# A change to a kernel

A Trainium2 kernel in raw Bass. Each change is traced through the code before it is run; then its result is given, and at the end why.

## The inputs

From the reference program:

~~~python
kernel_name = 'mk_macaron_d1_jaxref_r8_f4b648'
~~~

The reference program's inputs, by name, type and shape:

~~~text
L0_attn_x: float32 [4, 1024, 128]
L0_attn_wq: float32 [128, 128]
L0_attn_wk: float32 [128, 128]
L0_attn_wv: float32 [128, 256]
L0_attn_wg: float32 [128, 256]
L0_attn_wo: float32 [256, 128]
L0_ffn_w_freq_real: float32 [128, 128]
L0_ffn_w_freq_imag: float32 [128, 128]
L0_ffn_bias: float32 [128]
~~~

## The kernel

This version passes the check below. Lines that stand in the diff are not repeated here, as marked.

~~~python
import numpy as np
import concourse.bass as bass
from concourse import mybir
from contextlib import ExitStack
BATCHES, SEQ, D = 4, 1024, 128
HEADS, KEY, VAL = 8, 16, 32
PAIRS = HEADS // 2
CHUNK = 128
CHUNKS = SEQ // CHUNK
TILES = BATCHES * CHUNKS
QK = 2 * HEADS * KEY
VW = HEADS * VAL
VA = VAL + 1
LN_EPS = 1e-5
RMS_EPS = 1e-5
STEP = BATCHES
DEPTH = 5
COS_M, SIN_M, NEG_SIN_M, COS_C, CENTRE, IDENT, CAUSAL, BLOCK, PARITY = (
    slice(0, 128), slice(128, 256), slice(256, 384), slice(384, 512), slice(512, 640),
    slice(640, 768), slice(768, 896), slice(896, 896 + HEADS * VA),
    slice(896 + HEADS * VA, 898 + HEADS * VA))
CONST_A = 512
CONST_W = 898 + HEADS * VA
W_RE, W_IM, W_QKVG, W_O, W_BIAS = (
    slice(0, 128), slice(128, 256), slice(256, 256 + QK + 2 * VW),
    slice(1024, 1280), slice(1280, 1408))
WEIGHT_W = 1408
WARM = 26
# ... lines 29 to 41 stand in the diff
            return ctx.enter_context(nc.semaphore(name))
        cst = sb("cst", [128, CONST_W])
        wts = sb("wts", [128, WEIGHT_W])
        rope_t = sb("rope_t", [128, CHUNKS, 2, QK])
        floor_t = sb("floor_t", [128, CHUNKS, HEADS])
# ... lines 47 to 53 stand in the diff
        neg_half = sb("neg_half", [128, HEADS])
        x_in_t = sb("x_in_t", [128, STEP, 2 * D])
        xb = sb("xb", [128, 2, D])
        x1 = sb("x1", [128, STEP, D])
        x2 = sb("x2", [128, 2, D])
        xb2 = sb("xb2", [128, 2, D])
        x1t = sb("x1t", [128, CHUNK])
        x2t = sb("x2t", [128, CHUNK])
        bn = [sb(f"bn{n}", [128, 6]) for n in range(3)]
        mv = [sb(f"mv{n}", [128, 2]) for n in range(3)]
        ve = [sb(f"ve{n}", [128, 2, 1]) for n in range(3)]
        rs = [sb(f"rs{n}", [128, 2, 1]) for n in range(3)]
        term = sb("term", [128, 2, 2, QK])
# ... lines 67 to 74 stand in the diff
        osq = sb("osq", [128, HEADS, VAL])
        ssq = sb("ssq", [128, HEADS])
        ms = sb("ms", [128, HEADS])
        den = sb("den", [128, HEADS])
        w8 = sb("w8", [128, HEADS])
        rstd = sb("rstd", [128, HEADS, 1])
        og = sb("og", [128, 2, HEADS, VAL])
# ... lines 82 to 95 stand in the diff
        s_wffn, s_fourier, s_warm = sem("ffn_weights_in"), sem("fourier_in"), sem("warm_ready")
        s_rope = sem("rope_in")
        s_x = [sem(f"x_in{n}") for n in range(STEP)]
        s_setup_pe, s_setup_act, s_setup_pool = sem("setup_pe"), sem("setup_act"), sem("setup_pool")
        s_setup_dve = sem("setup_dve")
        s_dve_held, s_pe_held = sem("dve_held"), sem("pe_held")
# ... lines 102 to 116 stand in the diff
        s_ve = [sem(f"var_eps{n}") for n in range(3)]
        s_rs = [sem(f"rstd_norm{n}") for n in range(3)]
        def ge(eng, s, value):
            if not isinstance(value, int) or value > 0:
                eng.wait_ge(s, value)
        def upto(t):
            return min(t + 1, TILES) if isinstance(t, int) else t + 1
        def run(eng, slot):
            for s in range(2 * STEP):
                slot(s // STEP, s % STEP, lambda lag: 0 <= s - lag < TILES)
            with eng.Fori(2, CHUNKS) as i:
                for u in range(STEP):
                    slot(i, u, lambda lag: True)
            for s in range(TILES, TILES + DEPTH):
                slot(s // STEP, s % STEP, lambda lag: 0 <= s - lag < TILES)
        def tiles(i, u):
            return [i * STEP + u - lag for lag in range(DEPTH + 1)]
        def chunk_of(i, n):
            return i + n // BATCHES
        block = ctx.enter_context(nc.Block())
        @block.sync
        def _(sp):
            sp.dma_start(cst[:, 0:CONST_A], consts[:, 0:CONST_A]).then_inc(s_fourier, 16)
            for n in range(STEP):
                sp.dma_start(x_in_t[:, n, :], xin[n, :, :]).then_inc(s_x[n], 16)
            sp.dma_start(rope_t[:, 0, :, :],
                         rope[0, :, :].rearrange("p (s n) -> p s n", s=2)).then_inc(s_rope, 16)
            sp.dma_start(floor_t[:, :, :], floor).then_inc(s_floor, 16)
            def slot(i, u, tables, loads, stores):
                _, a, _, _, _, e = tiles(i, u)
                if tables and u == 0:
                    c = chunk_of(i, 0)
                    sp.wait_ge(s_rope, c * 16 + 16)
                    sp.dma_start(rope_t[:, bass.ds(c + 1, 1), :, :],
                                 rope[bass.ds(c + 1, 1), :, :].rearrange("o p (s n) -> p o s n", s=2)
                                 ).then_inc(s_rope, 16)
                if loads:
                    sp.wait_ge(s_bn[0], a + 1)
                    sp.wait_ge(s_xb, a + 1)
                    sp.wait_ge(s_f1, a + 1)
                    at = (u - 1) % STEP
                    sp.dma_start(x_in_t[:, at, :],
                                 xin[bass.ds(a + STEP, 1), :, :].rearrange("o p n -> (o p) n")
                                 ).then_inc(s_x[at], 16)
                if stores:
                    par = (u - 5) % 2
                    sp.wait_ge(s_res, e + 1)
                    sp.dma_start(out[bass.ds(e, 1), :, :].rearrange("o p n -> (o p) n"),
                                 res[:, par, :]).then_inc(s_out[par], 16)
            for s in range(2 * STEP):
                slot(s // STEP, s % STEP, True, s >= 1, s >= DEPTH)
            with sp.Fori(2, CHUNKS - 1) as i:
                for u in range(STEP):
                    slot(i, u, True, True, True)
            for s in range(TILES - STEP, TILES + DEPTH):
                slot(s // STEP, s % STEP, False, s - 1 + STEP < TILES, True)
            for n in range(2):
                sp.wait_ge(s_out[n], 16 * (TILES // 2))
        @block.gpsimd
        def _(pool):
            nc.gpsimd.memset(neg_half[:], -0.5)
            nc.gpsimd.memset(state[:], 0.0)
            nc.gpsimd.memset(v_aug[:, :, :, VAL:VA], 1.0).then_inc(s_setup_pool, 1)
            pool.wait_ge(s_wts, 16)
            nc.gpsimd.tensor_scalar(half_bias[:], wts[:, W_BIAS], 0.5, None,
                                    ALU.mult).then_inc(s_setup_pool, 1)
            pool.wait_ge(s_setup_pool, 2)
            def root(n, t, par):
                pool.wait_ge(s_ve[n], t + 1)
                nc.gpsimd.tensor_tensor(rs[n][:, par, :], ve[n][:, par, :], neg_half[:, 0:1],
                                        ALU.pow).then_inc(s_rs[n], 1)
            def slot(i, u, on):
                p, a, b, c, d, e = tiles(i, u)
                if on(4):
                    ge(pool, s_y, d)
                    pool.wait_ge(s_w8, d + 1)
                    nc.gpsimd.tensor_tensor(rstd[:, :, 0], w8[:], neg_half[:],
                                            ALU.pow).then_inc(s_rstd, 1)
                if on(5):
                    par = (u - 5) % 2
                    ge(pool, s_res, e - 1)
                    root(2, e, par)
                    pool.wait_ge(s_x2, e + 1)
                    nc.gpsimd.tensor_tensor(xb2[:, par, :], x2[:, par, :], half_bias[:],
                                            ALU.add).then_inc(s_xb2, 1)
                if on(2):
                    par = (u - 2) % 2
                    pool.wait_ge(s_term, b + 1)
                    ge(pool, s_st_ps, b - 1)
                    nc.gpsimd.tensor_tensor(qk[:, par, :], term[:, par, 0, :],
                                            term[:, par, 1, :], ALU.add).then_inc(s_qk, 1)
                if on(0):
                    ge(pool, s_x1, p - 1)
                    root(0, p, u % 2)
                    pool.wait_ge(s_x[u % STEP], chunk_of(i, u) * 16 + 16)
                    nc.gpsimd.tensor_tensor(xb[:, u % 2, :], x_in_t[:, u % STEP, 0:D],
                                            half_bias[:], ALU.add).then_inc(s_xb, 1)
                if on(1):
                    ge(pool, s_sg, a - 1)
                    root(1, a, (u - 1) % 2)
                if on(3):
                    pool.wait_ge(s_dst, c + 1)
                    pool.wait_ge(s_o, c + 1)
                    bt = (u - 3) % BATCHES
                    nc.gpsimd.tensor_tensor(state[:, bt, :], state[:, bt, :], d_state[:],
                                            ALU.add).then_inc(s_st, 1)
            run(pool, slot)
        @block.scalar
        def _(act):
            act.dma_start(wts[:, 0:256], weights[:, 0:256]).then_inc(s_wffn, 16)
# ... lines 227 to 240 stand in the diff
                if on(2):
                    act.wait_ge(s_x1t_ps, b + 1)
# ... lines 243 to 251 stand in the diff
                    act.wait_ge(s_rs[1], b + 1)
                    ge(act, s_st_ps, b - 1)
                    nc.scalar.activation(v_aug[:, par, :, 0:VAL],
# ... lines 255 to 271 stand in the diff
                    nc.scalar.activation(osq[:], o_v[:, :, 0:VAL], ACT.Square)
                    nc.scalar.activation(ssq[:], o_v[:, :, VAL], ACT.Square,
                                         scale=RMS_EPS ** 0.5).then_inc(s_osq, 1)
                if on(2):
                    par = (u - 2) % 2
                    act.wait_ge(s_g_ps, b + 1)
                    ge(act, s_og, b - 1)
                    nc.scalar.activation(sg[:, par, :, :],
                                         ps_vg[:, VW:2 * VW].rearrange("p (h d) -> p h d", h=HEADS),
                                         ACT.Silu, scale=rs[1][:, par, :]).then_inc(s_sg, 1)
            run(act, slot)
        @block.vector
        def _(dve):
            nc.vector.memset(warm[:], 1.0).then_inc(s_warm, 1)
            nc.vector.memset(ps_s0[:], 0.0)
            nc.vector.memset(ps_s1[:], 0.0).then_inc(s_setup_dve, 1)
            def stats(n, src):
                nc.vector.bn_stats(bn[n][:], src).then_inc(s_bn[n], 1)
            def aggregate(n, t):
                dve.wait_ge(s_bn[n], t + 1)
                dve.sem_inc(s_dve_held, 1)
                nc.vector.bn_aggr(mv[n][:], bn[n][:]).then_inc(s_mv[n], 1)
            def add_eps(n, t, par):
                dve.wait_ge(s_mv[n], t + 1)
                nc.vector.tensor_scalar(ve[n][:, par, :], mv[n][:, 1:2], LN_EPS, None,
                                        ALU.add).then_inc(s_ve[n], 1)
            def masked(n, c):
                dve.wait_ge(s_sc[n], c + 1)
                nc.vector.tensor_tensor(
                    probs[n][:], ps_s[n][:].rearrange("p (h i) -> p h i", h=PAIRS),
                    cst[:, CAUSAL].rearrange("p (o i) -> p o i", o=1).to_broadcast([128, PAIRS, CHUNK]),
                    ALU.mult).then_inc(s_p[n], 1)
            def slot(i, u, on):
                p, a, b, c, d, e = tiles(i, u)
                if on(5):
                    aggregate(2, e)
                if on(0):
                    dve.wait_ge(s_x[u % STEP], chunk_of(i, u) * 16 + 16)
                    stats(0, x_in_t[:, u % STEP, 0:D])
                if on(5):
                    add_eps(2, e, (u - 5) % 2)
                if on(0):
                    aggregate(0, p)
                if on(2):
                    par, ch = (u - 2) % 2, chunk_of(i, u - 2)
                    if u == 2:
                        dve.wait_ge(s_rope, ch * 16 + 16)
# ... lines 319 to 325 stand in the diff
                                                   ALU.mult, ALU.mult)
                    nc.vector.scalar_tensor_tensor(
                        term[:, par, 1, :].rearrange("p (m two) -> p m two", two=2), swapped,
                        rs[1][:, par, :],
                        rope_t[:, bass.ds(ch, 1), 1, :].rearrange("p o (m two) -> p (o m) two", two=2),
                        ALU.mult, ALU.mult).then_inc(s_term, 1)
                if on(1):
                    par = (u - 1) % 2
# ... lines 334 to 340 stand in the diff
                    add_eps(0, p, u % 2)
                if on(3):
                    if isinstance(c, int) and c == 0:
# ... lines 344 to 354 stand in the diff
                    dve.wait_ge(s_rstd, d + 1)
                    ge(dve, s_yt_ps, d)
                    nc.vector.tensor_tensor(y[:].rearrange("p (h d) -> p h d", h=HEADS),
                                            og[:, (u - 4) % 2, :, :],
                                            rstd[:].to_broadcast([128, HEADS, VAL]),
                                            ALU.mult).then_inc(s_y, 1)
                if on(5):
                    par = (u - 5) % 2
                    dve.wait_ge(s_f2, e + 1)
# ... lines 364 to 370 stand in the diff
                    add_eps(1, a, (u - 1) % 2)
                if on(3):
                    dve.wait_ge(s_o, c + 1)
                    dve.wait_ge(s_sg, c + 1)
                    nc.vector.tensor_tensor(og[:, (u - 3) % 2, :, :], o_v[:, :, 0:VAL],
                                            sg[:, (u - 3) % 2, :, :], ALU.mult).then_inc(s_og, 1)
                    dve.wait_ge(s_st_ps, c + 1)
                    ge(dve, s_st, c)
                    nc.vector.tensor_tensor(d_state[:], ps_s0[:, 0:HEADS * VA],
                                            cst[:, BLOCK], ALU.mult).then_inc(s_dst, 1)
                if on(4):
                    par = (u - 4) % 2
# ... lines 383 to 389 stand in the diff
                    nc.vector.tensor_reduce(ms[:], osq[:], AX.X, ALU.add).then_inc(s_ms, 1)
                    nc.vector.tensor_tensor(
                        den[:], ssq[:],
                        floor_t[:, bass.ds(chunk_of(i, u - 3), 1), :].rearrange("p o h -> p (o h)"),
                        ALU.max).then_inc(s_den, 1)
                if on(4):
                    dve.wait_ge(s_x2, d + 1)
                    stats(2, x2[:, (u - 4) % 2, :])
                if on(3):
                    dve.wait_ge(s_ms, c + 1)
                    dve.wait_ge(s_den, c + 1)
                    ge(dve, s_rstd, c)
                    nc.vector.scalar_tensor_tensor(w8[:], ms[:], 1.0 / VAL, den[:],
                                                   ALU.mult, ALU.add).then_inc(s_w8, 1)
            run(dve, slot)
        @block.tensor
        def _(pe):
# ... lines 407 to 424 stand in the diff
            def centred_projections():
                pe.wait_ge(s_wts, 16)
# ... lines 427 to 441 stand in the diff
                    pair, parity = n + 2 * (h // 2), h % 2
                    at = parity * PAIRS + pair
                    for i in range(0, CHUNK, 32):
                        last = mm(ps_o[i:i + 32, at * VA:(at + 1) * VA], probs[n][:, h, i:i + 32],
                                  v_aug[:, par, at, :], start=False, stop=(n == 1),
                                  skip_group_check=True)
                return last
            def slot(i, u, on):
# ... lines 450 to 521 stand in the diff
                if on(2):
                    pe.wait_ge(s_v, b + 1)
# ... lines 524 to 533 stand in the diff
            run(pe, slot)
def constants():
    f = np.float32
    n = np.arange(D)
    ang = 2.0 * np.pi * ((n[:, None] * n[None, :]) % D) / D
    heads = np.arange(HEADS)
    order = np.concatenate([heads[0::2], heads[1::2]])
    cst = np.zeros((128, CONST_W), f)
    cst[:, COS_M], cst[:, SIN_M], cst[:, NEG_SIN_M] = np.cos(ang), np.sin(ang), -np.sin(ang)
    cst[:, CENTRE] = np.eye(D) - 1.0 / D
    cst[:, COS_C] = np.cos(ang)
    cst[0, COS_C] = 0.0
    cst[:, IDENT] = np.eye(128)
    cst[:, CAUSAL] = n[:, None] <= n[None, :]
    cst[:, BLOCK] = (n[:, None] // KEY == order[None, :]).repeat(VA, 1)
    cst[:, PARITY] = (n[:, None] // KEY) % 2 == np.arange(2)[None, :]
    lin = np.linspace(0.0, 1.0, KEY // 2).astype(f)
    angle = np.repeat(f(1.0) / np.power(f(10000.0), lin), 2).astype(f)
    pos = np.arange(SEQ, dtype=f)
    turn = (pos[:, None] * angle[None, :]).astype(f).astype(np.float64)
    cos, sin = np.cos(turn), np.sin(turn) * np.where(np.arange(KEY) % 2, 1.0, -1.0)
    decay = np.log1p(-np.power(2.0, -5.0 - heads)).astype(f).astype(np.float64)
    grow = np.exp(pos.astype(np.float64)[:, None] * decay[None, :])
    rope = np.empty((SEQ, 2, 2, HEADS, KEY), np.float64)
    for n_, tab in enumerate((cos, sin)):
        rope[:, n_, 0] = tab[:, None, :] * grow[:, :, None]
        rope[:, n_, 1] = tab[:, None, :] / grow[:, :, None] * KEY ** -0.5
    rope = rope.reshape(CHUNKS, CHUNK, 2 * QK).astype(f)
    rows = np.cumsum(grow, axis=0)[:, order]
    floor = (rows * RMS_EPS).reshape(CHUNKS, CHUNK, HEADS).transpose(1, 0, 2)
    return cst, rope, np.ascontiguousarray(floor).astype(f)
def kernel(L0_attn_x, L0_attn_wq, L0_attn_wk, L0_attn_wv, L0_attn_wg, L0_attn_wo,
           L0_ffn_w_freq_real, L0_ffn_w_freq_imag, L0_ffn_bias):
    import concourse.bacc as bacc
    from concourse.bass_utils import run_bass_kernel_spmd
    def by_parity(w):
        return w.reshape(-1, PAIRS, 2, VAL).transpose(0, 2, 1, 3).reshape(-1, VW)
    x = np.asarray(L0_attn_x).reshape(BATCHES, CHUNKS, CHUNK, D).transpose(1, 0, 2, 3)
    x = x.reshape(TILES, CHUNK, D)
    xin = np.ascontiguousarray(np.concatenate([x, x.transpose(0, 2, 1)], axis=2))
    wo = by_parity(np.asarray(L0_attn_wo).T).T.reshape(2, 128, D).transpose(1, 0, 2).reshape(128, 2 * D)
    weights = np.ascontiguousarray(np.concatenate([
        np.asarray(L0_ffn_w_freq_real), np.asarray(L0_ffn_w_freq_imag),
        np.asarray(L0_attn_wq), np.asarray(L0_attn_wk),
        by_parity(np.asarray(L0_attn_wv)), by_parity(np.asarray(L0_attn_wg)), wo,
        np.repeat(np.asarray(L0_ffn_bias).reshape(1, D), 128, axis=0)], axis=1))
    cst, rope, floor = constants()
    nc = bacc.Bacc("TRN2", target_bir_lowering=False, num_devices=1)
    arrays = {"xin": xin, "weights": weights, "consts": cst, "rope": rope, "row_floor": floor}
    aps = [nc.dram_tensor(n, v.shape, mybir.dt.float32, kind="ExternalInput").ap()
           for n, v in arrays.items()]
    out = nc.dram_tensor("out", (TILES, CHUNK, D), mybir.dt.float32, kind="ExternalOutput").ap()
    macaron_kernel(nc, *aps, out)
    got = run_bass_kernel_spmd(nc, [arrays], core_ids=[0]).results[0]["out"]
    return got.reshape(CHUNKS, BATCHES, CHUNK, D).transpose(1, 0, 2, 3).reshape(BATCHES, SEQ, D)
~~~

## The check

Each version is built for the chip and then run in the instruction-level simulator with its race detector on. The run must end, and the outputs must be finite and agree with the reference within bounds. A version can fail by a data race, a semaphore race, a deadlock, NaN or inf, wrong values, a read of memory that it has not written, or a refusal by the build. The simulator fills memory that was never written with NaN and refuses most reads of bytes that still belong to an earlier tile.

## Change 1, to the kernel above

~~~diff
--- before.py
+++ after.py
@@ -29,13 +29,14 @@
 def macaron_kernel(nc: bass.Bass, xin: bass.AP, weights: bass.AP, consts: bass.AP,
                    rope: bass.AP, floor: bass.AP, out: bass.AP):
     fp32 = mybir.dt.float32
+    fp32r = mybir.dt.float32r
     ALU = mybir.AluOpType
     ACT = mybir.ActivationFunctionType
     AX = mybir.AxisListType
     ctx = ExitStack()
     with ctx:
-        def sb(name, shape):
-            return ctx.enter_context(nc.sbuf_tensor(name, shape, fp32))
+        def sb(name, shape, dtype=fp32):
+            return ctx.enter_context(nc.sbuf_tensor(name, shape, dtype))
         def bank(name):
             return ctx.enter_context(nc.psum_tensor(name, [128, 512], fp32))
         def sem(name):
@@ -47,7 +48,8 @@
         ident = cst[:, IDENT]
         a_t = sb("a_t", [128, 128])
         b_t = sb("b_t", [128, 128])
-        warm = ctx.enter_context(nc.sbuf_tensor("warm", [128, 512], mybir.dt.bfloat16))
+        warm = sb("warm", [128, 512], mybir.dt.bfloat16)
+        ident_r = sb("ident_r", [128, 128], fp32r)
         m_c = sb("m_c", [128, 128])
         w_c = sb("w_c", [128, QK + 2 * VW])
         half_bias = sb("half_bias", [128, 128])
@@ -67,8 +69,13 @@
         qk = sb("qk", [128, 2, QK])
         v_aug = sb("v_aug", [128, 2, HEADS, VA])
         sg = sb("sg", [128, 2, HEADS, VAL])
-        k_t = sb("k_t", [128, CHUNK])
-        q_pad = sb("q_pad", [128, 2, CHUNK])
+        q_t = sb("q_t", [128, CHUNK])
+        qk_hl = sb("qk_hl", [128, 2 * PAIRS + 1, 4, 32], fp32r)
+        hl_flat = qk_hl[:].rearrange("p n b f -> p (n b f)")
+        q_hl = hl_flat[:, 0:512].rearrange("p (n b f) -> p n b f", n=PAIRS, b=4)
+        k_hl = hl_flat[:, 544:1056].rearrange("p (n b f) -> p n b f", n=PAIRS, b=4)
+        k_st = sb("k_st", [128, PAIRS, CHUNK], fp32r)
+        q_st = sb("q_st", [128, PAIRS, 2, CHUNK], fp32r)
         probs = [sb(f"probs{n}", [128, PAIRS, CHUNK]) for n in range(2)]
         state = sb("state", [128, BATCHES, HEADS * VA])
         d_state = sb("d_state", [128, HEADS * VA])
@@ -82,14 +89,15 @@
         y = sb("y", [128, HEADS * VAL])
         y_t = sb("y_t", [128, 2, CHUNK])
         res = sb("res", [128, 2, D])
-        ps_qk = bank("ps_qk")
+        ps_f = bank("ps_f")
         ps_vg = bank("ps_vg")
         ps_s0 = bank("ps_s0")
         ps_s1 = bank("ps_s1")
         ps_o = bank("ps_o")
-        ps_t2 = bank("ps_t2")
-        ps_t1 = bank("ps_t1")
-        ps_f = bank("ps_f")
+        ps_k = bank("ps_k")
+        ps_q = bank("ps_q")
+        ps_t = bank("ps_t")
+        F_AT = slice(QK, QK + D)
         ps_s = [ps_s0, ps_s1]
         o_v = ps_o[:, 0:HEADS * VA].rearrange("p (h d) -> p h d", h=HEADS)
         s_wts, s_cst, s_floor = sem("wts_in"), sem("cst_in"), sem("floor_in")
@@ -102,15 +110,15 @@
         s_out = [sem(f"out_stored{n}") for n in range(2)]
         (s_f1, s_x1, s_xb, s_x1t_ps, s_x1t, s_qk_ps, s_v_ps, s_g_ps, s_term, s_qk, s_v, s_sg,
          s_qkt_ps, s_qkt, s_o, s_osq, s_ms, s_den, s_w8, s_rstd, s_og, s_y, s_yt_ps, s_yt,
-         s_wo, s_x2, s_xb2, s_x2t_ps, s_x2t, s_st_ps, s_dst, s_st, s_f2, s_res) = [sem(n) for n in (
+         s_wo, s_x2, s_xb2, s_x2t_ps, s_x2t, s_st_ps, s_dst, s_st, s_f2, s_res, s_hi, s_lo, s_kst_ps, s_qst_ps, s_st_qk) = [sem(n) for n in (
              "f1_done", "x1_ready", "xb_ready", "x1t_in_psum", "x1t_ready", "qk_in_psum",
              "v_in_psum", "g_in_psum", "rope_terms", "qk_ready", "v_ready", "silu_ready", "qkt_in_psum",
              "qkt_ready", "o_done", "o_squares", "o_mean_sq", "den_ready", "w8_ready",
              "rstd_ready", "gated", "y_ready", "yt_in_psum", "yt_ready", "wo_done",
              "x2_ready", "xb2_ready", "x2t_in_psum", "x2t_ready", "dstate_in_psum",
-             "dstate_masked", "state_ready", "f2_done", "res_ready")]
+             "dstate_masked", "state_ready", "f2_done", "res_ready", "qk_hi", "qk_lo",
+             "kstack_in_psum", "qstack_in_psum", "stacks_ready")]
         s_sc = [sem(f"scores_done{n}") for n in range(2)]
-        s_pair = [sem(f"pair_scored{n}") for n in range(2)]
         s_p = [sem(f"probs_ready{n}") for n in range(2)]
         s_bn = [sem(f"bn_stats{n}") for n in range(3)]
         s_mv = [sem(f"mean_var{n}") for n in range(3)]
@@ -227,14 +235,15 @@
             act.dma_start(wts[:, 256:], weights[:, 256:]).then_inc(s_wts, 16)
             act.dma_start(cst[:, CONST_A:], consts[:, CONST_A:]).then_inc(s_cst, 16)
             act.wait_ge(s_setup_pe, 1)
-            nc.scalar.copy(a_t[:], ps_qk[:, 0:128])
-            nc.scalar.copy(b_t[:], ps_qk[:, 128:256]).then_inc(s_setup_act, 1)
+            nc.scalar.copy(a_t[:], ps_f[:, 0:128])
+            nc.scalar.copy(b_t[:], ps_f[:, 128:256]).then_inc(s_setup_act, 1)
             act.wait_ge(s_setup_pe, 2)
-            nc.scalar.mul(m_c[:], ps_qk[:, 256:384], 0.5 / D).then_inc(s_setup_act, 1)
+            nc.scalar.mul(m_c[:], ps_f[:, 256:384], 0.5 / D).then_inc(s_setup_act, 1)
             act.wait_ge(s_cst, 16)
             act.wait_ge(s_setup_pe, 3)
             nc.scalar.copy(w_c[:, 0:512], ps_vg[:])
-            nc.scalar.copy(w_c[:, 512:768], ps_t2[:, 0:256]).then_inc(s_setup_act, 1)
+            nc.scalar.copy(w_c[:, 512:768], ps_k[:, 0:256])
+            nc.scalar.copy(ident_r[:], ident).then_inc(s_setup_act, 1)
             act.wait_ge(s_setup_pool, 2)
             def slot(i, u, on):
                 p, a, b, c, d, e = tiles(i, u)
@@ -243,9 +252,9 @@
                 if on(5):
                     act.wait_ge(s_x2t_ps, e + 1)
                 if on(2):
-                    nc.scalar.copy(x1t[:], ps_t1[:, 0:CHUNK]).then_inc(s_x1t, 1)
-                if on(5):
-                    nc.scalar.copy(x2t[:], ps_t1[:, CHUNK:2 * CHUNK]).then_inc(s_x2t, 1)
+                    nc.scalar.copy(x1t[:], ps_t[:, 0:CHUNK]).then_inc(s_x1t, 1)
+                if on(5):
+                    nc.scalar.copy(x2t[:], ps_t[:, CHUNK:2 * CHUNK]).then_inc(s_x2t, 1)
                 if on(2):
                     par = (u - 2) % 2
                     act.wait_ge(s_v_ps, b + 1)
@@ -255,17 +264,28 @@
                                          ps_vg[:, 0:VW].rearrange("p (h d) -> p h d", h=HEADS),
                                          ACT.Copy, scale=rs[1][:, par, :]).then_inc(s_v, 1)
                 if on(2):
+                    act.wait_ge(s_qk, b + 1)
+                    ge(act, s_qst_ps, b)
+                    nc.scalar.copy(qk_hl[:, 0:2 * PAIRS, 1:3, :],
+                                   qk[:, (u - 2) % 2, :].rearrange("p (n o f) -> p n o f", o=1, f=32)
+                                   .to_broadcast([128, 2 * PAIRS, 2, 32])).then_inc(s_hi, 1)
+                if on(2):
                     act.wait_ge(s_qkt_ps, b + 1)
                 if on(4):
                     act.wait_ge(s_yt_ps, d + 1)
                 if on(4):
-                    nc.scalar.copy(y_t[:], ps_t2[:, 2 * CHUNK:].rearrange("p (n c) -> p n c", n=2)
+                    nc.scalar.copy(y_t[:], ps_t[:, 2 * CHUNK:].rearrange("p (n c) -> p n c", n=2)
                                    ).then_inc(s_yt, 1)
                 if on(2):
+                    nc.scalar.copy(q_t[:], ps_t[:, 0:CHUNK]).then_inc(s_qkt, 1)
+                    act.wait_ge(s_kst_ps, b + 1)
+                    nc.scalar.copy(k_st[:], ps_k[:].rearrange("p (n c) -> p n c", n=PAIRS))
+                    act.wait_ge(s_qst_ps, b + 1)
                     for n in range(2):
-                        nc.scalar.activation(q_pad[:, n, :], ps_t2[:, 0:CHUNK], ACT.Copy,
-                                             scale=cst[:, PARITY.start + n:PARITY.start + n + 1])
-                    nc.scalar.copy(k_t[:], ps_t2[:, CHUNK:2 * CHUNK]).then_inc(s_qkt, 1)
+                        last = nc.scalar.activation(
+                            q_st[:, :, n, :], ps_q[:].rearrange("p (n c) -> p n c", n=PAIRS),
+                            ACT.Copy, scale=cst[:, PARITY.start + n:PARITY.start + n + 1])
+                    last.then_inc(s_st_qk, 1)
                 if on(3):
                     act.wait_ge(s_og, c + 1)
                     ge(act, s_w8, c)
@@ -319,7 +339,7 @@
                     dve.wait_ge(s_qk_ps, b + 1)
                     dve.wait_ge(s_rs[1], b + 1)
                     ge(dve, s_qk, b - 1)
-                    src = ps_qk[:, 0:QK]
+                    src = ps_f[:, 0:QK]
                     swapped = src.rearrange("p (m two) -> p m two", two=2)[:, :, ::-1]
                     nc.vector.scalar_tensor_tensor(term[:, par, 0, :], src, rs[1][:, par, :],
                                                    rope_t[:, bass.ds(ch, 1), 0, :],
@@ -334,7 +354,7 @@
                     dve.wait_ge(s_f1, a + 1)
                     dve.wait_ge(s_rs[0], a + 1)
                     dve.wait_ge(s_xb, a + 1)
-                    nc.vector.scalar_tensor_tensor(x1[:, (u - 1) % STEP, :], ps_f[:, 0:D],
+                    nc.vector.scalar_tensor_tensor(x1[:, (u - 1) % STEP, :], ps_f[:, F_AT],
                                                    rs[0][:, par, :], xb[:, par, :],
                                                    ALU.mult, ALU.add).then_inc(s_x1, 1)
                 if on(0):
@@ -344,11 +364,20 @@
                         dve.wait_ge(s_cst, 16)
                         dve.wait_ge(s_floor, 16)
                     masked(0, c)
+                if on(3):
+                    masked(1, c)
+                if on(2):
+                    dve.wait_ge(s_hi, b + 1)
+                    whole = [qk[:, (u - 2) % 2, n * 128:(n + 1) * 128]
+                             .rearrange("p (n o f) -> p n o f", o=1, f=32)
+                             .to_broadcast([128, PAIRS, 2, 32]) for n in range(2)]
+                    nc.vector.tensor_tensor(k_hl[:, :, 2:4, :], whole[1], k_hl[:, :, 0:2, :],
+                                            ALU.subtract)
+                    nc.vector.tensor_tensor(q_hl[:, :, 0:4:3, :], whole[0], q_hl[:, :, 1:3, :],
+                                            ALU.subtract).then_inc(s_lo, 1)
                 if on(1):
                     dve.wait_ge(s_x1, a + 1)
                     stats(1, x1[:, (u - 1) % STEP, :])
-                if on(3):
-                    masked(1, c)
                 if on(1):
                     aggregate(1, a)
                 if on(4):
@@ -364,7 +393,7 @@
                     dve.wait_ge(s_rs[2], e + 1)
                     dve.wait_ge(s_xb2, e + 1)
                     ge(dve, s_out[par], 16 * (i * (STEP // 2) + (u - 5) // 2))
-                    nc.vector.scalar_tensor_tensor(res[:, par, :], ps_f[:, 0:D],
+                    nc.vector.scalar_tensor_tensor(res[:, par, :], ps_f[:, F_AT],
                                                    rs[2][:, par, :], xb2[:, par, :],
                                                    ALU.mult, ALU.add).then_inc(s_res, 1)
                 if on(1):
@@ -383,7 +412,7 @@
                     dve.wait_ge(s_wo, d + 1)
                     ge(dve, s_x2t_ps, d - 1)
                     ge(dve, s_xb2, d - 1)
-                    nc.vector.tensor_tensor(x2[:, par, :], ps_f[:, 0:D],
+                    nc.vector.tensor_tensor(x2[:, par, :], ps_f[:, F_AT],
                                             x1[:, (u - 4) % STEP, :], ALU.add).then_inc(s_x2, 1)
                 if on(3):
                     dve.wait_ge(s_osq, c + 1)
@@ -407,18 +436,18 @@
             mm = nc.tensor.matmul
             pe.wait_ge(s_warm, 1)
             for _ in range(WARM):
-                mm(ps_t1[:], warm[:, 0:128], warm[:], start=True, stop=True)
+                mm(ps_t[:], warm[:, 0:128], warm[:], start=True, stop=True)
             pe.wait_ge(s_fourier, 16)
             pe.wait_ge(s_wffn, 16)
             w_re, w_im = wts[:, W_RE], wts[:, W_IM]
             cos_m, sin_m, neg_sin, cos_c = (cst[:, n] for n in (COS_M, SIN_M, NEG_SIN_M, COS_C))
-            mm(ps_qk[:, 0:128], w_re, cos_c, start=True, stop=False)
-            mm(ps_qk[:, 0:128], w_im, sin_m, start=False, stop=True)
-            mm(ps_qk[:, 128:256], w_im, cos_c, start=True, stop=False)
-            mm(ps_qk[:, 128:256], w_re, neg_sin, start=False, stop=True).then_inc(s_setup_pe, 1)
+            mm(ps_f[:, 0:128], w_re, cos_c, start=True, stop=False)
+            mm(ps_f[:, 0:128], w_im, sin_m, start=False, stop=True)
+            mm(ps_f[:, 128:256], w_im, cos_c, start=True, stop=False)
+            mm(ps_f[:, 128:256], w_re, neg_sin, start=False, stop=True).then_inc(s_setup_pe, 1)
             pe.wait_ge(s_setup_act, 1)
-            mm(ps_qk[:, 256:384], a_t[:], cos_m, start=True, stop=False)
-            mm(ps_qk[:, 256:384], b_t[:], neg_sin, start=False, stop=True).then_inc(s_setup_pe, 1)
+            mm(ps_f[:, 256:384], a_t[:], cos_m, start=True, stop=False)
+            mm(ps_f[:, 256:384], b_t[:], neg_sin, start=False, stop=True).then_inc(s_setup_pe, 1)
             pe.wait_ge(s_setup_act, 2)
             pe.wait_ge(s_setup_dve, 1)
             pe.wait_ge(s_setup_pool, 2)
@@ -427,15 +456,19 @@
                 pe.wait_ge(s_cst, 16)
                 mm(ps_vg[:], cst[:, CENTRE], wts[:, W_QKVG.start:W_QKVG.start + 512],
                    start=True, stop=True)
-                mm(ps_t2[:, 0:256], cst[:, CENTRE], wts[:, W_QKVG.start + 512:W_QKVG.stop],
+                mm(ps_k[:, 0:256], cst[:, CENTRE], wts[:, W_QKVG.start + 512:W_QKVG.stop],
                    start=True, stop=True).then_inc(s_setup_pe, 1)
                 pe.wait_ge(s_setup_act, 3)
-            def scores(pair):
-                ps = ps_s[pair % 2][:].rearrange("p (h i) -> p h i", h=PAIRS)
-                rows, at = slice(32 * pair, 32 * pair + 32), 2 * (pair // 2)
-                for j in range(0, CHUNK, 32):
-                    last = mm(ps[j:j + 32, at:at + 2, j:CHUNK], k_t[rows, j:j + 32],
-                              q_pad[rows, :, j:CHUNK], start=True, stop=True)
+            def scores(n):
+                for pair in (n, n + 2):
+                    last = mm(ps_s[n][:, pair // 2 * 2 * CHUNK:(pair // 2 + 1) * 2 * CHUNK],
+                              k_st[:, pair, :], q_st[:, pair, :, :], start=True, stop=True)
+                last.then_inc(s_sc[n], 1)
+            def stack(ps, src):
+                for pair in range(PAIRS):
+                    last = mm(ps[:, pair * CHUNK:(pair + 1) * CHUNK],
+                              src[:, pair, :, :].rearrange("p b f -> p (b f)"), ident_r[:],
+                              start=True, stop=True)
                 return last
             def weigh(n, par):
                 for h in range(PAIRS):
@@ -450,72 +483,68 @@
                 p, a, b, c, d, e = tiles(i, u)
                 if isinstance(b, int) and b == 0:
                     centred_projections()
-                if on(3):
-                    pe.wait_ge(s_qkt, c + 1)
+                if on(2):
+                    ge(pe, s_yt, upto(d - 1))
+                    ge(pe, s_qkt, upto(b - 1))
+                    pe.wait_ge(s_x1, b + 1)
+                    nc.tensor.transpose(ps_t[:, 0:CHUNK], x1[:, (u - 2) % STEP, :],
+                                        ident).then_inc(s_x1t_ps, 1)
+                if on(5):
+                    pe.wait_ge(s_x2, e + 1)
+                    ge(pe, s_yt, upto(d - 1))
+                    ge(pe, s_qkt, upto(b - 1))
+                    nc.tensor.transpose(ps_t[:, CHUNK:2 * CHUNK], x2[:, (u - 5) % 2, :],
+                                        ident).then_inc(s_x2t_ps, 1)
+                if on(3):
+                    pe.wait_ge(s_st_qk, c + 1)
                     ge(pe, s_dst, c)
-                    pe.sem_inc(s_pe_held, 1)
-                    scores(0).then_inc(s_pair[0], 1)
-                if on(2):
-                    ge(pe, s_x2t, e)
-                    pe.wait_ge(s_x1, b + 1)
-                    nc.tensor.transpose(ps_t1[:, 0:CHUNK], x1[:, (u - 2) % STEP, :],
-                                        ident).then_inc(s_x1t_ps, 1)
-                if on(5):
-                    pe.wait_ge(s_x2, e + 1)
-                    ge(pe, s_x2t, e)
-                    nc.tensor.transpose(ps_t1[:, CHUNK:2 * CHUNK], x2[:, (u - 5) % 2, :],
-                                        ident).then_inc(s_x2t_ps, 1)
-                if on(3):
+                    scores(0)
                     ge(pe, s_p[1], c)
-                    pe.sem_inc(s_pe_held, 1)
-                    scores(1).then_inc(s_pair[1], 1)
+                    scores(1)
                 if on(2):
                     pe.wait_ge(s_x1t, b + 1)
-                    ge(pe, s_term, b)
-                    mm(ps_qk[:, 0:QK], x1t[:], w_c[:, 0:QK], start=True, stop=True).then_inc(s_qk_ps, 1)
+                    ge(pe, s_x2, upto(e))
+                    mm(ps_f[:, 0:QK], x1t[:], w_c[:, 0:QK], start=True, stop=True).then_inc(s_qk_ps, 1)
                 if on(1):
                     ge(pe, s_x2, upto(e))
                     pe.wait_ge(s_x[(u - 1) % STEP], chunk_of(i, u - 1) * 16 + 16)
-                    mm(ps_f[:, 0:D], x_in_t[:, (u - 1) % STEP, D:2 * D], m_c[:],
+                    mm(ps_f[:, F_AT], x_in_t[:, (u - 1) % STEP, D:2 * D], m_c[:],
                        start=True, stop=True).then_inc(s_f1, 1)
-                if on(3):
-                    for n in range(2):
-                        pe.wait_ge(s_pair[n], c + 1)
-                        pe.sem_inc(s_pe_held, 1)
-                        scores(2 + n).then_inc(s_sc[n], 1)
                 if on(2):
                     ge(pe, s_sg, b)
                     mm(ps_vg[:, 0:VW], x1t[:], w_c[:, QK:QK + VW], start=True, stop=True).then_inc(s_v_ps, 1)
-                if on(5):
-                    pe.wait_ge(s_x2t, e + 1)
-                    ge(pe, s_x1, upto(a))
-                    mm(ps_f[:, 0:D], x2t[:], m_c[:], start=True, stop=True).then_inc(s_f2, 1)
                 if on(3):
                     ge(pe, s_osq, c)
                     ge(pe, s_st, c - 1)
-                    bt = (u - 3) % BATCHES
-                    half = PAIRS * VA
-                    for n in range(2):
-                        mm(ps_o[:, n * half:(n + 1) * half], q_pad[:, n, :],
-                           state[:, bt, n * half:(n + 1) * half], start=(n == 0), stop=False,
-                           skip_group_check=True)
+                    mm(ps_o[:, 0:HEADS * VA], q_t[:], state[:, (u - 3) % BATCHES, :],
+                       start=True, stop=False, skip_group_check=True)
                     pe.wait_ge(s_v, c + 1)
                     for n in range(2):
                         pe.wait_ge(s_p[n], c + 1)
                         last = weigh(n, (u - 3) % 2)
                     last.then_inc(s_o, 1)
+                if on(5):
+                    pe.wait_ge(s_x2t, e + 1)
+                    ge(pe, s_term, upto(b))
+                    ge(pe, s_x1, upto(a))
+                    mm(ps_f[:, F_AT], x2t[:], m_c[:], start=True, stop=True).then_inc(s_f2, 1)
+                if on(4):
+                    pe.wait_ge(s_y, d + 1)
+                    ge(pe, s_x1t, upto(b))
+                    ge(pe, s_x2t, upto(e))
+                    nc.tensor.transpose(ps_t[:, 2 * CHUNK:3 * CHUNK], y[:, 0:128], ident)
+                    nc.tensor.transpose(ps_t[:, 3 * CHUNK:4 * CHUNK], y[:, 128:256],
+                                        ident).then_inc(s_yt_ps, 1)
                 if on(2):
                     pe.wait_ge(s_qk, b + 1)
-                    ge(pe, s_yt, upto(d - 1))
-                    nc.tensor.transpose(ps_t2[:, 0:CHUNK], qk[:, (u - 2) % 2, 0:128], ident)
-                    nc.tensor.transpose(ps_t2[:, CHUNK:2 * CHUNK], qk[:, (u - 2) % 2, 128:256],
+                    ge(pe, s_x1t, upto(b))
+                    ge(pe, s_x2t, upto(e))
+                    nc.tensor.transpose(ps_t[:, 0:CHUNK], qk[:, (u - 2) % 2, 0:128],
                                         ident).then_inc(s_qkt_ps, 1)
-                if on(4):
-                    pe.wait_ge(s_y, d + 1)
-                    ge(pe, s_qkt, upto(b - 1))
-                    nc.tensor.transpose(ps_t2[:, 2 * CHUNK:3 * CHUNK], y[:, 0:128], ident)
-                    nc.tensor.transpose(ps_t2[:, 3 * CHUNK:4 * CHUNK], y[:, 128:256],
-                                        ident).then_inc(s_yt_ps, 1)
+                    pe.wait_ge(s_lo, b + 1)
+                    ge(pe, s_st_qk, b)
+                    stack(ps_k, k_hl).then_inc(s_kst_ps, 1)
+                    stack(ps_q, q_hl).then_inc(s_qst_ps, 1)
                 if on(3):
                     mm(ps_s0[:, 0:HEADS * VA], qk[:, (u - 3) % 2, 128:256], v_aug[:, (u - 3) % 2, :, :],
                        start=True, stop=True).then_inc(s_st_ps, 1)
@@ -524,10 +553,11 @@
                     mm(ps_vg[:, VW:], x1t[:], w_c[:, QK + VW:], start=True, stop=True).then_inc(s_g_ps, 1)
                 if on(4):
                     pe.wait_ge(s_yt, d + 1)
+                    ge(pe, s_term, upto(b))
                     ge(pe, s_x1, upto(a))
                     ge(pe, s_res, upto(e))
                     for n in range(2):
-                        last = mm(ps_f[:, 0:D], y_t[:, n, :],
+                        last = mm(ps_f[:, F_AT], y_t[:, n, :],
                                   wts[:, W_O.start + n * 128:W_O.start + (n + 1) * 128],
                                   start=(n == 0), stop=(n == 1))
                     last.then_inc(s_wo, 1)
~~~

### Trace

**Step 1. The hunks in order.**
1. `fp32r` is added and `sb` takes a dtype.
2. `warm` is declared through `sb`; `ident_r` [128,128] fp32r is new.
3. `k_t` and `q_pad` go. New are `q_t`, `qk_hl` [128,9,4,32] with views `q_hl` (flat 0:512) and `k_hl` (flat 544:1056), `k_st` and `q_st`.
4. Banks are now `ps_f, ps_vg, ps_s0, ps_s1, ps_o, ps_k, ps_q, ps_t`. `F_AT` is columns 256:384 of `ps_f`.
5. Semaphores `s_hi, s_lo, s_kst_ps, s_qst_ps, s_st_qk` are added; `s_pair` is removed.
6. ACT setup reads `ps_f` and `ps_k` and writes `ident_r`.
7. ACT slot: `ps_t1` becomes `ps_t`; the copy into `qk_hl` and the stack copies are added.
8. DVE: QK source is `ps_f[:, 0:QK]`; x1, x2 and res read `ps_f[:, F_AT]`; `masked(1)` moves up; the low parts are new.
9. PE: setup banks, `scores`, `stack` and the slot order change.

**Step 2. Layout of the split.** The ACT copy writes `qk_hl[:, 0:2 * PAIRS, 1:3, :]`. For n=0..3 that is blocks 1 and 2 of `q_hl`. For n=4 it is flat 4·128+32=544 to 608, which is blocks 0 and 1 of `k_hl` pair 0; for n=7 it is 928 to 992, blocks 0 and 1 of pair 3. DVE fills `k_hl[:, :, 2:4, :]` (608:672 for pair 0, up to 1056 for pair 3, inside 1152) and `q_hl[:, :, 0:4:3, :]`, blocks 0 and 3. Contraction gives hi·lo, hi·hi, lo·hi and lo·lo, the full product. Every block read by `stack` is written first, under `s_hi` and `s_lo`. Three free dimensions suffice for each operand, and all writers of fp32r matmul operands write fp32r tiles. No unwritten read appears.

**Step 3. Scores and the state product.** Out columns for pairs 0 and 2 on `ps_s0` are 0:256 and 256:512, the same head places as before. Both use `start=True`, but neither accumulates, so clearing the bank's bits costs nothing. The entries that were not computed before are now computed and still masked by CAUSAL. `PARITY` depends on the partition mod 32, which matches row `(b f)`. The single `q_t` product with `state` covers all heads, because `d_state` is multiplied by `cst[:, BLOCK]`, so other heads' rows are zero. Values hold.

**Step 4. Do the new stacks have reuse hazards?** ACT rewrites `qk_hl` after `ge(act, s_qst_ps, b)`, so tile b-1's stacks have been read. `k_st` is rewritten after `s_kst_ps >= b+1`; on PE that stack is behind `scores` of tile c in the same slot, and the Trainium skill's page on TensorE says matmuls start and complete in program order. `ps_k` and `ps_q` are rewritten after `ge(pe, s_st_qk, b)`, signalled by ACT's last read. `q_t` is rewritten after `s_qkt_ps >= b+1`, behind the `ps_o` product. These close.

**Step 5. Bank `ps_t`.** PE's x1t and x2t writes wait for `s_yt` and `s_qkt` of the previous slot. ACT waits for both `s_x1t_ps` and `s_x2t_ps` before either copy, so PE does not write one half while ACT reads the other. The y and q transposes wait for `s_x1t` and `s_x2t`, and ACT again waits for both `s_qkt_ps` and `s_yt_ps` first. In slot 2 only x1t and q exist, and the same waits order them. The bank is guarded as a whole.

**Step 6. Is `ps_f` guarded the same way?** Formerly QK lived in `ps_qk` and the Fourier results in another bank. Now both share `ps_f`. PE issues, in one slot:
`ge(pe, s_x2, upto(e))`, `mm(ps_f[:, 0:QK], x1t[:], ...).then_inc(s_qk_ps, 1)`, then
`ge(pe, s_x2, upto(e))`, the `s_x` wait, `mm(ps_f[:, F_AT], x_in_t..., m_c[:], ...).then_inc(s_f1, 1)`.
DVE runs the two `term` instructions from `ps_f[:, 0:QK]` after `s_qk_ps >= b+1`, `s_rs[1] >= b+1` and `s_qk >= b-1`.

Take slot s=2: p=2, a=1, b=0, e=-3. `upto(e)` is -2, so the `s_x2` waits vanish. PE issues QK of tile 0, then f1 of tile 1 after `s_x[1] >= 16`, the first load into that place. DVE needs `s_qk_ps >= 1`, which rises when QK completes, and `s_rs[1] >= 1`, which comes from tile 0's statistics. Nothing makes f1 wait for `s_term >= 1`, and nothing makes DVE wait for `s_f1 >= 2` before `term`; DVE's `dve.wait_ge(s_f1, a + 1)` stands later, before x1.

Does another chain order them? DVE's earlier work in the slot (`stats(0)`, `add_eps`, `aggregate`) waits on `s_x` and on statistics, none of it on f1 of tile 1. Pool's `root(1, 0)` belongs to tile 0. The printed lines give no path.

In a middle slot, i=3, u=0: s=12, a=11, b=10, e=7. f1 waits `s_x2 >= 8`, which concerns tile 7, not `s_term >= 11`. The `s_x` load wait names input bytes only. In the last slot with both, s=32 (a=31, b=30), it is the same.

**Step 7. Do disjoint columns excuse it?** Columns 0:256 and 256:384 are both inside one 2 KiB bank, and all 128 partitions are used by both. The Trainium skill's page "PSUM — Partial Sum Buffer" states that a TensorE write and a VectorE read of one bank and quadrant at once collide even at disjoint columns, with no arbitration. f1 follows QK directly on PE, while DVE is released by QK's completion, so the two can overlap.

**Step 8. Other accesses to `ps_f`.** f2 has `ge(pe, s_term, upto(b))` and `ge(pe, s_x1, upto(a))`; wo adds `s_res`. The next QK waits on `s_x1t`, which follows the previous x1, and on `s_x2` of the previous slot's wo, issued after res. Those are ordered; only f1 against `term` lacks the wait.

**Step 9. Deadlock.** DVE's low part waits for `s_hi`, which ACT issues before its wait on `s_qkt_ps`; ACT's hi copy itself waits for `s_qk` and the earlier stacks. `masked(1)` needs `scores` from stacks made a slot earlier. PE's f2 waits on `term`, which DVE issues before anything that needs f2. No cycle is found.

**Step 10. Weighing.** Layout, values, space of eight banks, and the new stacks hold up. The earliest fault is slot 2: f1 of tile 1 written to `ps_f` while DVE reads QK of tile 0 from it, with no ordering on any schedule. It repeats in every later slot that has both. The forecast is a PSUM bank conflict reported as a data race.

Verdict before the run: it fails with a data race (chance of passing: 12 in 100).

### Result

The version failed with a data race.

~~~text
PsumBankConflict: PSUM bank conflict (core 0): DVE READ(ps_f) and the earlier PE WRITE(ps_f) both use PSUM bank 0, partitions 0-31, and nothing orders them: the earlier instruction is PE instruction #38 and engine DVE is only synchronized with PE instructions through #37.
Prior Instruction I-1756 :  PE Matmult wait:S[x_in1]>=16 out=[dt.float32@ps_f_set+256:[[512, 128], [1, 128]]] in=[dt.float32@m_c_set:[[128, 128], [1, 128]], dt.float32@x_in_t_set+384:[[1024, 128], [1, 128]]] start_tensor_calc=True stop_tensor_calc=True tile_size=(128, 128) tile_position=(0, 0)  update:S[f1_done]++1
Current Instruction I-915 : DVE TensorScalarPtr wait:S[rstd_norm1]>=1 out=[dt.float32@term_set:[[1024, 128], [1, 256]]] in=[dt.float32@ps_f_set:[[512, 128], [1, 256]], dt.float32@rs1_set:[[2, 128], [1, 1]], dt.float32@rope_t_set:[[4096, 128], [1, 256]]] op0=AluOpType.mult reverse0=False op1=AluOpType.mult reverse1=False apply_transpose=False is_tensor_scalar_addr=False is_scalar_tensor_tensor=True is_tensor_tensor_scan=False negate_second_output=False 
~~~

## Trying a fix

Step 6 found this: PE #38, the f1 matmul into `ps_f` columns 256:384, against DVE's `term` read of columns 0:256, with DVE synchronized only through #37. PE must wait for `s_term` of tile b before f1, as f2 and wo already do.

~~~diff
--- before.py
+++ after.py
@@ -507,4 +507,5 @@
                     mm(ps_f[:, 0:QK], x1t[:], w_c[:, 0:QK], start=True, stop=True).then_inc(s_qk_ps, 1)
                 if on(1):
+                    ge(pe, s_term, upto(b))
                     ge(pe, s_x2, upto(e))
                     pe.wait_ge(s_x[(u - 1) % STEP], chunk_of(i, u - 1) * 16 + 16)
~~~

The count b+1 comes with the second `term` instruction, so both reads end before f1 writes. Slot 1 has b = -1 and drops the wait. The new risk is deadlock, but QK is issued before the wait, and `term` otherwise needs statistics and copies of earlier slots; x1, which needs f1, comes later on DVE. The other `ps_f` accesses have waits. A fault in the new stacks, or in accuracy, could still have been hidden. Chance of passing: 85 in 100.

The patched version passed the check.

The run confirms that the added wait ends the conflict and that it makes no deadlock; the patched version was not run on a chip. It is a cure: f1 cannot start until both `term` reads are done. It gives up the overlap of f1 with those reads, and the V projection, behind f1 on PE, waits too, though it writes `ps_vg`. Change 1 is kept whole.

## Why change 1 failed

The deciding rule is on the Trainium skill's PSUM page: a TensorE write and a VectorE read in one bank and quadrant at the same time collide even at disjoint columns, raising an error and mostly giving the reader wrong data. On a chip the two would collide wherever they overlap in time; the version was not run on one.

Before the change, `ps_qk` and `ps_f` were separate banks, so f1 could be written while DVE read QK.

The trace in hindsight. Steps 6 and 7 decided it, and their findings hold. Step 6 ran slot 2 with a=1 and b=0 and looked for a wait in either direction between f1 and `term`; the message shows that same pair. Step 7 named the bank rule that makes disjoint columns no excuse. One aside in step 6 is wrong for slot 2: the only `add_eps` ahead of `term` stands under `on(5)`, which is off there, and `add_eps(0, p, u % 2)` comes after x1. The finding does not rest on it.

Step 8's claim that the other `ps_f` accesses are ordered, and step 9's finding of no cycle, fit the patched version passing with those waits still in place.

To carry over. When a change puts two matmul results into the same quadrants of one PSUM bank, check that each matmul into them is ordered before or after each access to them by another engine, even where the columns are disjoint.
